# A change to a kernel

A Trainium2 kernel in raw Bass. Each change is traced through the code before it is run; then its result is given, and at the end why.

## The inputs

The reference program's inputs, by name, type and shape:

~~~text
x: float32 [2, 64, 64, 128]
L0_conv_w_qkv: float32 [128, 384]
L0_conv_pos_emb_h: float32 [127, 32]
L0_conv_pos_emb_w: float32 [127, 32]
L1_conv_w_in: float32 [128, 512]
L1_conv_conv_w: float32 [3, 3, 1, 256]
L1_conv_conv_b: float32 [256]
L1_conv_w_xproj: float32 [256, 40]
L1_conv_w_dt: float32 [8, 256]
L1_conv_b_dt: float32 [256]
L1_conv_A_log: float32 [256, 16]
L1_conv_D_param: float32 [256]
L1_conv_ln_w: float32 [256]
L1_conv_ln_b: float32 [256]
L1_conv_w_out: float32 [256, 128]
L2_attn_w_query: float32 [128, 128]
L2_attn_w_key: float32 [128, 128]
L2_attn_w_value: float32 [128, 128]
L2_ffn_sigma: float32 [16]
L2_ffn_phi: float32 [4096, 16]
L2_ffn_M_u: float32 [4, 3, 128, 128]
L2_ffn_M_phi_plus: float32 [4, 16, 128, 128]
L2_ffn_M_phi_minus: float32 [4, 16, 128, 128]
L2_ffn_log_weights: float32 [4]
L2_ffn_gumbel: float32 [4]
L3_attn_Wk: float32 [8, 64, 128]
L3_attn_Wq: float32 [8, 64, 128]
L3_attn_Wv: float32 [8, 128, 128]
L3_ffn_router_w: float32 [128, 8]
L3_ffn_router_b: float32 [8]
L3_ffn_expert_w: float32 [8, 128, 128]
L3_ffn_expert_b: float32 [8, 128]
~~~

## The kernel

This version passes the check below. Parts that the changes do not touch are left out, as marked.

~~~python
from contextlib import ExitStack
import concourse.bass as bass
from concourse import mybir
F32 = mybir.dt.float32
F32R = mybir.dt.float32r
ALU = mybir.AluOpType
ACT = mybir.ActivationFunctionType
AX = mybir.AxisListType
P = 128
BATCH = 2
SIDE = 64
L = SIDE * SIDE
TOK = BATCH * L
TW = 512
NT = TOK // TW
NTB = L // TW
KT = L // P
class Mem:
    def __init__(self, nc, stage):
        self.nc, self.stage, self.stack, self.blocks, self.held = nc, stage, ExitStack(), ExitStack(), []
# ... lines 21 to 32 left out
    def sb(self, name, shape, dtype=F32):
        return self.stack.enter_context(self.nc.sbuf_tensor(f"{self.stage}_{name}", shape, dtype))
    def ps(self, name, shape, dtype=F32):
        return self.stack.enter_context(self.nc.psum_tensor(f"{self.stage}_ps_{name}", shape, dtype))
    def sem(self, name):
        self.held.append(self.stack.enter_context(self.nc.semaphore(f"{self.stage}_sem_{name}")))
        return self.held[-1]
    def block(self):
        return self.blocks.enter_context(self.nc.Block())
class Chain:
    def __init__(self, eng, sem):
        self.eng, self.sem, self.n = eng, sem, 0
    def step(self, ins):
# ... lines 46 to 52 left out
def group_norm(nc, stage, x, xn, group_mean, eps, addend=None, x_sum=None):
    with Mem(nc, stage) as m:
        xs = m.sb("x", [P, TOK])
        more = m.sb("addend", [P, TOK]) if addend is not None else None
        xo = m.sb("xn", [P, TOK])
        added, sum_stored = m.sem("added"), m.sem("sum_stored")
# ... lines 59 to 66 left out
        rstd = m.sb("reciprocal", [P, BATCH, 1])
# ... lines 68 to 73 left out
        def _(sp):
# ... lines 75 to 79 left out
            if more is not None:
                sp.wait_ge(added, BATCH)
                sp.dma_start(x_sum, xs[:, :]).then_inc(sum_stored, 16)
                sp.wait_ge(sum_stored, 16)
            for b in range(BATCH):
                sp.wait_ge(normed, b + 1)
                sp.dma_start(xn[:, b * L:(b + 1) * L], xo[:, b * L:(b + 1) * L]).then_inc(stored, 16)
            sp.wait_ge(stored, 16 * BATCH)
        @block.vector
        def _(dve):
            own_chain = Chain(dve, own)
            dve.wait_ge(loaded, 16 * BATCH * (1 if more is None else 2))
            if more is not None:
                for b in range(BATCH):
                    part = slice(b * L, (b + 1) * L)
                    dve.tensor_tensor(xs[:, part], xs[:, part], more[:, part], ALU.add).then_inc(added, 1)
                dve.wait_ge(added, BATCH)
# ... lines 97 to 105 left out
            dve.tensor_tensor(mom[:, :, 1:2], msq[:, :, :], aggr[:, :, 1:2], ALU.add).then_inc(moments, 1)
# ... lines 107 to 110 left out
            dve.tensor_scalar(std[:, :, :], var[:, :, :], 0.0, eps, ALU.max, ALU.add).then_inc(variance, 1)
            dve.wait_ge(deviation, 1)
            own_chain.link(dve.reciprocal(rstd[:, :, :], var[:, :, :]))
            for b in range(BATCH):
                part = slice(b * L, (b + 1) * L)
                dve.tensor_scalar(xo[:, part], xs[:, part], grp[:, b, 0:1], rstd[:, b, 0:1], ALU.subtract, ALU.mult).then_inc(normed, 1)
# ... lines 117 to 125 left out
def layer_norm(nc, stage, x, xn, channel_mean, ident_in, eps):
    LOT = 4
    LOTS, COLS = NT // LOT, LOT * TW // P
    with Mem(nc, stage) as m:
        xs, xc, sq = m.sb("x", [P, TOK]), m.sb("centred", [P, TOK]), m.sb("square", [P, TOK])
        cm, ident = m.sb("channel_mean", [P, P]), m.sb("ident", [P, P])
# ... lines 132 to 141 left out
        def _(sp):
            sp.dma_start(cm[:, :], channel_mean).then_inc(weights, 16)
            sp.dma_start(ident[:, :], ident_in).then_inc(weights, 16)
# ... lines 145 to 147 left out
            for q in range(LOTS):
                part = slice(q * LOT * TW, (q + 1) * LOT * TW)
                sp.wait_ge(normed, (q + 1) * LOT)
                sp.dma_start(xn[:, part], xc[:, part]).then_inc(stored, 16)
# ... lines 152 to 197 left out
        def _(dve):
            dve.memset(epst[:, :], eps).then_inc(own, 1)
            def normalise(t):
                dve.wait_ge(spread, t + 1)
                dve.tensor_tensor(xc[:, at(t)], xc[:, at(t)], wide_ps[:, t % 2, :], ALU.mult).then_inc(normed, 1)
            def invert(q):
                dve.wait_ge(deviation, q + 1)
                dve.reciprocal(rstd[:, q, :], std[:, q, :]).then_inc(recip, 1)
            for t in range(NT):
# ... lines 207 to 209 left out
                dve.tensor_tensor(xc[:, at(t)], xs[:, at(t)], mean_ps[:, t % 2, :], ALU.subtract).then_inc(centred, 1)
                if t % LOT == 1 and t > LOT:
                    invert(t // LOT - 1)
                if t >= LOT + 2:
                    dve.wait_ge(squared, t - LOT - 1)
                    normalise(t - LOT - 2)
            invert(LOTS - 1)
# ... lines 217 to 260 stand in the diff
        def f(ap):
            return ap.bitcast(F32)
        @block.sync
# ... lines 264 to 270 stand in the diff
                    it = b * HEADS + h
                    sp.wait_ge(filled, it * JOBS + 1)
# ... lines 273 to 287 stand in the diff
                pe.wait_ge(image_in, it * 16 + 16)
                pe.wait_ge(w_in, it * 16 + 16)
                n = 0
# ... lines 291 to 297 stand in the diff
                        bank_free(n)
                        pe.matmul(ps[:, n % 4, :], w[:, part * P:(part + 1) * P], xs[:, t * TW:(t + 1) * TW],
                                  start=True, stop=True).then_inc(filled, 1)
                        n += 1
                for half in range(2):
                    bank_free(n)
                    for t in range(KT // 2):
                        tok = (half * KT // 2 + t) * P
                        ins = pe.matmul(ps[:, n % 4, t * D:(t + 1) * D], xs[:, tok:tok + P], w[:, 2 * P:2 * P + D],
# ... lines 307 to 309 left out
                for g in range(NTB):
                    bank_free(n)
                    for k in range(8):
                        x = 8 * g + k
                        ins = pe.matmul(ps[0:SIDE, n % 4, k * SIDE:(k + 1) * SIDE], eh[:, SIDE - 1 - x:2 * SIDE - 1 - x],
# ... lines 315 to 326 left out
                pe.wait_ge(copied, it * JOBS + JOBS)
                pe.wait_ge(taken, it * TAKEN + TAKEN)
                def max_unit(row, u, first=False):
                    bank, keys = ps[:, MAX0 + u % 2, :], slice(u % KC * TW, (u % KC + 1) * TW)
                    if u == 0:
                        pe.wait_ge(fetched, row + 1)
# ... lines 333 to 336 left out
                    pe.matmul(bank, rn[:, at], cells[:, keys], start=False, stop=True).then_inc(max_filled, 1)
                def turn(row):
                    pe.wait_ge(wide_ok, row + 1)
                    for k in range(QT):
                        ins = pe.matmul(ps[0:SIDE, MAX0, k * P:(k + 1) * P], mxw[:, k, :], ident[:, :], start=True, stop=True)
                    ins.then_inc(turned, 1)
                def score(row, queries, i, first=False):
                    if i == 0:
                        pe.wait_ge(shifted, row + 1)
                    if i >= 3:
                        pe.wait_ge(expd, row * KT + (i - 2))
                    elif i < 2 and not first:
                        pe.wait_ge(expd, row * KT + (i - 1))
                    o, keys = ps[:, i % 3, :], slice(i * P, (i + 1) * P)
# ... lines 351 to 372 stand in the diff
                                unit += 1
                            if i == KT - 5:
# ... lines 375 to 391 stand in the diff
                turn(row0)
                for i in range(2):
                    score(row0, slice(0, TW), i, first=True)
                attend(row0, 0, 0, head=True)
                pe.sem_inc(entered, 1)
                with pe.Fori(0, NTB // 2 - 1) as jj:
                    for k in (1, 2):
                        attend(row0 + jj * 2 + k, jj * (2 * TW) + k * TW, k % 2)
                attend(row0 + (NTB - 1), (NTB - 1) * TW, 1, tail=True)
        @block.scalar
        def _(act):
            act.wait_ge(cells_ok, 1)
            with act.Fori(0, BATCH * HEADS) as it:
                n = 0
                for part in range(2):
                    for t in range(NTB):
                        act.wait_ge(filled, it * JOBS + (n + 2))
                        cols, bank = slice(t * TW, (t + 1) * TW), n % 4
                        if part == 0:
                            act.activation(q32[:, cols], ps[0:D, bank, :], ACT.Copy)
                            act.activation(qs[:, cols], ps[:, bank, :], ACT.Copy).then_inc(copied, 1)
                        else:
                            act.activation(ks[:, cols], ps[:, bank, :], ACT.Copy, scale=SCALE).then_inc(copied, 1)
                        n += 1
# ... lines 416 to 422 stand in the diff
                    act.activation(r32[0:SIDE, g * TW:(g + 1) * TW], ps[0:SIDE, n % 4, :], ACT.Copy).then_inc(copied, 1)
                    n += 1
                for g in range(NTB):
                    act.wait_ge(filled, it * JOBS + (n + 2))
# ... lines 427 to 472 stand in the diff
                job0 = it * JOBS
                n = 0
                for t in range(NTB):
                    dve.wait_ge(copied, job0 + (n + 1))
                    cols, bank = slice(t * TW, (t + 1) * TW), n % 4
                    for s in (D, 3 * D):
                        ins = dve.tensor_tensor(qs[s:s + D, cols], ps[s:s + D, bank, :], f(qs[s:s + D, cols]), ALU.subtract)
                    ins.then_inc(taken, 1)
                    n += 1
                for t in range(NTB):
                    dve.wait_ge(copied, job0 + (n + 1))
                    cols, bank = slice(t * TW, (t + 1) * TW), n % 4
# ... lines 485 to 491 stand in the diff
                    n += 1
                for g in range(NTB):
                    dve.wait_ge(copied, job0 + (n + 1))
                    dst, src = (r[SIDE:P, :].rearrange("p (x y) -> p y x", y=SIDE)[:, 8 * g:8 * g + 8, :] for r in (rh, r32))
                    dve.tensor_copy(dst, src).then_inc(taken, 1)
                    n += 1
                assert n == JOBS
                def fetch(start):
                    dve.tensor_copy(qn[:, :], f(qs[:, start:start + TW]))
                    dve.tensor_copy(rn[:, :], f(rh[:, start:start + TW])).then_inc(fetched, 1)
                def shift(row, start):
# ... lines 503 to 505 left out
                    for u in range(UNITS):
                        dve.wait_ge(max_filled, row * UNITS + (u + 1))
                        dve.tensor_reduce(mx8[:, u // KC, u % KC:u % KC + 1], ps[:, MAX0 + u % 2, :], AX.X, ALU.max).then_inc(max_taken, 1)
                    dve.wait_ge(max_taken, row * UNITS + UNITS)
                    link(dve.tensor_reduce(mx[:, :], mx8[:, :, :], AX.X, ALU.max), 1)
                    dve.tensor_copy(mxw[:, :, :], mx[:, :].rearrange("p (t a) -> p t a", a=1).to_broadcast((P, QT, SIDE))).then_inc(wide_ok, 1)
                    dve.wait_ge(turned, row + 1)
                    cols = slice(start, start + TW)
                    link(dve.tensor_tensor(r32[0:SIDE, cols], r32[0:SIDE, cols], ps[0:SIDE, MAX0, :], ALU.subtract), 2)
                    link(dve.tensor_copy(rh[:, cols], r32[:, cols]), 3)
                    dve.tensor_tensor(rl[:, cols], r32[:, cols], f(rh[:, cols]), ALU.subtract).then_inc(shifted, 1)
# ... lines 517 to 529 stand in the diff
                dve.sem_inc(entered, 1)
                for j in range(NTB):
# ... lines 532 to 544 stand in the diff
CHUNKS = L // W
def in_chunks(steps):
    return steps.rearrange("p (q t) -> p q t", t=W)
def scan_order(image, direction):
    part, (step, _), base = list(image.ap[0]), image.ap[1], image.offset
# ... lines 550 to 553 left out
    last = base + (L - 1) * step
    strides = (SIDE, 1) if direction == 2 else (1, SIDE)
    return bass.AP(image.tensor, last, [part] + [[-s * step, SIDE] for s in strides])
def mamba_prepare(nc, stage, xn, gates, u_img, delta, du, bc, w_in, conv_w, conv_b, w_x, w_dt, b_dt, ident_in):
    PADW = SIDE + 2
    ROWS = TW // SIDE
# ... lines 560 to 580 left out
    with Mem(nc, stage) as m:
        xs, wi = m.sb("xn", [P, L]), m.sb("w_in", [P, 4 * P])
        cw, cb, bd = m.sb("conv_w", [P, INNER_TILES, 9]), m.sb("conv_b", [P, INNER_TILES]), m.sb("b_dt", [P, INNER_TILES])
        wx, wd, ident = m.sb("w_x", [P, INNER_TILES, 64 + RANK]), m.sb("w_dt", [RANK, INNER_TILES * P]), m.sb("ident", [P, P])
# ... lines 585 to 588 left out
        s, e, ln = m.sb("step", [P, L]), m.sb("exp", [P, L]), m.sb("log", [P, L])
# ... lines 590 to 593 left out
        ps = m.ps("all", [P, 8, TW])
# ... lines 595 to 603 left out
        def times_u(eng, g, d):
# ... lines 605 to 608 left out
            eng.tensor_tensor(dus[:, d % 2, :].rearrange("p (a c) -> p a c", c=SIDE), s[:, :].rearrange("p (a c) -> p a c", c=SIDE),
                              scan_order(xa[:, g % INNER_TILES, :], d), ALU.mult).then_inc(du_ok[d % 2], 1)
        @block.sync
        def _(sp):
            for dst, src in ((wi, w_in), (cw, conv_w), (cb, conv_b), (bd, b_dt), (wx, w_x), (wd, w_dt), (ident, ident_in)):
                sp.dma_start(dst[:], src).then_inc(const, 16)
            for b in range(BATCH):
                if b:
                    sp.wait_ge(filled, number["gate", b - 1, 1, last] + 1)
                sp.dma_start(xs[:, :], xn[:, b * L:(b + 1) * L]).then_inc(image_in, 16)
# ... lines 619 to 643 left out
        def _(pe):
            pe.wait_ge(const, 112)
            pe.wait_ge(diagonals, 18)
            for n, (kind, b, ct, t) in enumerate(plan):
# ... lines 648 to 658 left out
                elif kind == "conv":
                    pe.wait_ge(act_taken, act_number["inner", b, ct, last] + 1)
                    for tap in range(9):
                        src = padded[:, ROWS * t + tap // 3:ROWS * t + tap // 3 + ROWS, tap % 3:tap % 3 + SIDE]
# ... lines 663 to 675 left out
        def _(act):
            act.wait_ge(const, 112)
            act.wait_ge(border, 1)
            for kind, b, ct, t in act_jobs:
# ... lines 680 to 706 left out
                else:
                    if t == 0 and b:
                        act.wait_ge(filled, number["step", b - 1, 1, last] + 1)
                    ins = act.activation(rank[:, cols], bank[0:RANK, :], ACT.Copy)
                ins.then_inc(act_taken, 1)
                if kind == "rank" and t == last:
                    for k in range(INNER_TILES):
                        h = b * INNER_TILES + k
                        act.wait_ge(dve_taken, dve_number["step", b, k, last] + 1)
# ... lines 716 to 719 left out
                        act.activation(e[:, :], e[:, :], ACT.Exp, scale=-1.0).then_inc(expd, 1)
                        act.wait_ge(expd, h + 1)
                        act.activation(ln[:, :], e[:, :], ACT.Ln, bias=one[:, :]).then_inc(logged, 1)
        @block.vector
        def _(dve):
# ... lines 725 to 731 left out
            def convolve(b, ct, t):
# ... lines 733 to 739 left out
                for tap in range(9):
                    src = padded[:, ROWS * t + tap // 3:ROWS * t + tap // 3 + ROWS, tap % 3:tap % 3 + SIDE]
# ... lines 742 to 780 left out
def mamba_scan(nc, stage, delta, du, bc, ys, a_log, pick_in, ident_in):
# ... lines 782 to 784 left out
    with Mem(nc, stage) as m:
# ... lines 786 to 788 left out
        raw_pick, pick, ident = m.sb("raw_pick", [64, 32]), m.sb("pick", [64, 32], F32R), m.sb("ident", [P, P])
# ... lines 790 to 796 left out
        const, pick_ok, exp_a, a_ok = m.sem("const"), m.sem("pick_ok"), m.sem("exp_a"), m.sem("a_ok")
# ... lines 798 to 801 left out
        weighed, summed, y_taken, stored = m.sem("weighed"), m.sem("summed"), m.sem("y_taken"), m.sem("stored")
# ... lines 803 to 826 left out
        def _(pe):
# ... lines 828 to 830 left out
            with pe.Fori(0, GROUPS * CHUNKS // 2) as pair:
                for q in range(2):
                    it = pair * 2 + q
                    u0 = it * UNITS
                    def spread(dst, row):
                        ones = pick[:, row:row + 1].to_broadcast((64, P))
# ... lines 837 to 955 left out
def mamba_finish(nc, stage, x, x_out, ys, u_img, gates, d_param, ln_w, ln_b, w_out, inner_mean, eps):
    with Mem(nc, stage) as m:
        yd, acc = m.sb("direction", [P, 2, L]), m.sb("acc", [P, INNER_TILES, L])
# ... lines 959 to 966 left out
        const, x_in, own, eps_ok = m.sem("const"), m.sem("x_in"), m.sem("own"), m.sem("eps_ok")
        part_in, part_used = [m.sem("part_in0"), m.sem("part_in1")], m.sem("part_used")
        gate_in = [m.sem("gate_in0"), m.sem("gate_in1")]
        combined, meaned, centred, squared, varied, rooted, gated, outed, added, stored = (m.sem(n) for n in (
# ... lines 971 to 974 left out
        def _(sp):
            for dst, src in ((dp, d_param), (lw, ln_w), (lb, ln_b), (wo, w_out), (mean, inner_mean)):
                sp.dma_start(dst[:], src).then_inc(const, 16)
            for b in range(BATCH):
                for ct in range(INNER_TILES):
                    g = b * INNER_TILES + ct
                    for d in range(PARTS):
# ... lines 982 to 984 left out
                        src = in_chunks(u_img[b, ct]) if d == DIRS else ys[g * CHUNKS:(g + 1) * CHUNKS, d].rearrange("q p t -> p q t")
# ... lines 986 to 1078 left out
def full_attention(nc, stage, xn, x, x_out, wq, wk, wv, ident_in, first_in):
# ... lines 1080 to 1083 left out
    JOBS = 3 * NTB
    SLOTS = 8
    with Mem(nc, stage) as m:
        xs = m.sb("xn", [P, L])
        w = m.sb("w", [P, 3, P])
        ident, ones = m.sb("ident", [P, P]), m.sb("ones", [P, P])
# ... lines 1090 to 1097 left out
        pt = m.sb("probs", [P, SLOTS, TW])
        acc = m.sb("probs_sum", [P, 2, TW])
        inv, res, o = m.sb("inverse", [P, TW]), m.sb("x", [P, 2, TW]), m.sb("out", [P, 2, TW])
        ps = m.ps("all", [P, 8, TW])
        MAX0, OUT0, SUM = 3, 5, 7
        const, first_ok, ones_ok, entered = m.sem("const"), m.sem("first_ok"), m.sem("ones_ok"), m.sem("entered")
        image_in, filled, copied, taken, own = m.sem("image_in"), m.sem("filled"), m.sem("copied"), m.sem("taken"), m.sem("own")
        fetched = m.sem("fetched")
        max_filled, max_taken, wide_ok = m.sem("max_filled"), m.sem("max_taken"), m.sem("wide_ok")
        turned, shifted = m.sem("turned"), m.sem("shifted")
        scored, expd, weighed, added = m.sem("scored"), m.sem("expd"), m.sem("weighed"), m.sem("added")
        summed, inverted, scaled, done = m.sem("summed"), m.sem("inverted"), m.sem("scaled"), m.sem("done")
# ... lines 1110 to 1112 left out
        def f(ap):
            return ap.bitcast(F32)
# ... lines 1115 to 1134 left out
        def _(pe):
# ... lines 1136 to 1140 left out
            with pe.Fori(0, BATCH) as it:
# ... lines 1142 to 1171 left out
                def score(row, queries, slot, i, head=False):
                    if i == 0:
                        pe.wait_ge(shifted, row + 1)
                    if i >= 3:
                        pe.wait_ge(expd, row * KT + (i - 2))
                    elif i < 2 and not head:
                        pe.wait_ge(expd, row * KT + (i - 1))
                    bank, keys = ps[:, i % 3, :], slice(i * P, (i + 1) * P)
                    pe.matmul(bank, first[:, :], shift[:, slot, :], start=True, stop=False)
                    pe.matmul(bank, kh[:, keys], qh[:, queries], start=False, stop=False)
                    pe.matmul(bank, kh[:, keys], ql[:, queries], start=False, stop=False)
                    pe.matmul(bank, kl[:, keys], qh[:, queries], start=False, stop=True).then_inc(scored, 1)
                def finish(row, slot):
                    pe.wait_ge(added, row * KT + (KT + SLOTS))
                    pe.wait_ge(inverted, row + 1)
                    pe.matmul(ps[:, SUM, :], ones[:, :], acc[:, slot, :], start=True, stop=True).then_inc(summed, 1)
                def attend(row, start, slot, head=False, tail=False):
                    queries, following = bass.ds(start, TW), bass.ds(start + TW, TW)
# ... lines 1190 to 1224 left out
        def _(act):
            with act.Fori(0, BATCH) as it:
# ... lines 1227 to 1238 left out
                with act.Fori(0, NTB) as j:
                    tile0 = it * (NTB * KT) + j * KT
# ... lines 1241 to 1262 left out
        def _(dve):
# ... lines 1264 to 1269 left out
            with dve.Fori(0, BATCH) as it:
# ... lines 1271 to 1290 left out
                def divide(row, j):
                    slot = j % 2
# ... lines 1293 to 1310 left out
RANGES = 4
def spectral_prepare(nc, stage, xn, x, y0, u_tok, scales, logits_in, gumbel_in, sigma_in, m_u, ident_in, exchange_in, rank_in):
    TAPS, K = 3, 16
    with Mem(nc, stage) as m:
        pad = TAPS - 1
        xs = m.sb("xn", [P, BATCH, L + pad])
        y = m.sb("y", [P, TOK])
        ident, mu, mr = m.sb("ident", [P, P]), m.sb("m_u", [P, 4, TAPS * P]), m.sb("m_range", [P, RANGES, TAPS * P])
# ... lines 1319 to 1325 left out
        shifted, expd, rooted = m.sem("shifted"), m.sem("expd"), m.sem("rooted")
        turned, copied, ranged, auto, added, stored, scales_ok = (
# ... lines 1328 to 1421 left out
def spectral(nc, stage, u_tok, y0, y_out, scales_in, phi, m_phi):
    K, HALF = 16, L // 2
    CHUNKS, BLOCKS = HALF // TW, HALF // P
    ODD = HALF
    WIDTH = 2 * HALF + 1
    YJOBS = BATCH * CHUNKS * 2
    LINKS = 5 + 8
    with Mem(nc, stage) as m:
# ... lines 1430 to 1437 left out
        ps = m.ps("all", [P, 6, TW])
        loaded, u_in, u_split, own = m.sem("loaded"), m.sem("u_in"), m.sem("u_split"), m.sem("own")
        t_in, m_in, piece_done, matrices = m.sem("t_in"), m.sem("m_in"), m.sem("piece_done"), m.sem("matrices")
        convolved, taken, mixed, added, stored = (m.sem(n) for n in ("convolved", "taken", "mixed", "added", "stored"))
        block = m.block()
        def f(ap):
            return ap.bitcast(F32)
# ... lines 1445 to 1466 left out
        def _(pe):
            pe.wait_ge(u_split, 2)
            with pe.Fori(0, K // 2) as kk:
                for s in range(2):
                    k8, k1 = kk * 16 + s * 8, kk * 2 + s
                    job0, y0job = (kk * 2 + s) * 2 * YJOBS + 1, (kk * 2 + s) * YJOBS + 1
                    pe.wait_ge(piece_done, k8 + 9)
                    def conv(n):
                        b, c, par, kind = n // 16, n // 4 % 4, n // 2 % 2, n % 2
                        src = par if kind == 0 else 1 - par
                        t0 = 0 if kind == 0 else ODD + par
# ... lines 1478 to 1515 left out
        def _(dve):
# ... lines 1517 to 1546 left out
            def add(k, i):
# ... lines 1548 to 1566 left out
def linear_attention(nc, stage, xn, x, x_out, wk_t, wq, wv_t, ident_in):
    H, KQ = 8, 64
    with Mem(nc, stage) as m:
        xs, res = m.sb("xn", [P, TOK]), m.sb("x", [P, TOK])
        ident, wks, wvs = m.sb("ident", [P, P]), m.sb("wk", [P, H * KQ]), m.sb("wv", [P, H * P])
# ... lines 1572 to 1580 left out
        loaded, turned, copied, grammed = (m.sem(n) for n in ("loaded", "turned", "copied", "grammed"))
        gram_ok, kg_done, kg_ok, ktv_done, ktv_ok, mixed, mix_ok = (
            m.sem(n) for n in ("gram_ok", "kg_done", "kg_ok", "ktv_done", "ktv_ok", "mixed", "mix_ok"))
        outed, added, stored = m.sem("outed"), m.sem("added"), m.sem("stored")
        block = m.block()
        @block.sync
        def _(sp):
            for dst, src in ((ident, ident_in), (wks, wk_t), (wvs, wv_t), (wqs, wq), (xs, xn), (res, x)):
                sp.dma_start(dst[:], src).then_inc(loaded, 16)
            for b in range(BATCH):
                sp.wait_ge(added, NTB * (b + 1))
# ... lines 1592 to 1594 left out
        def _(pe):
            pe.wait_ge(loaded, 96)
            for b in range(BATCH):
                for t in range(KT + 1):
                    n = b * KT + t
                    if t < KT:
                        if n >= 4:
                            pe.wait_ge(copied, n - 3)
                        pe.transpose(tr_ps[:, n % 4, 0:P], xs[:, b * L + t * P:b * L + (t + 1) * P], ident[:, :]).then_inc(turned, 1)
                    if t >= 1:
                        u = n - 1
                        pe.wait_ge(copied, u + 1)
# ... lines 1607 to 1622 left out
                for t in range(NTB):
                    n = b * NTB + t
                    pe.wait_ge(copied, KT * (b + 1))
                    if n >= 4:
                        pe.wait_ge(added, n - 3)
                    pe.matmul(tr_ps[:, n % 4, :], mix[:, b, :], xs[:, n * TW:(n + 1) * TW], start=True, stop=True).then_inc(outed, 1)
                if b + 1 < BATCH:
                    pe.wait_ge(added, NTB * (b + 1))
        @block.vector
        def _(dve):
            dve.wait_ge(loaded, 96)
            for b in range(BATCH):
                for t in range(KT):
# ... lines 1636 to 1639 left out
                    dve.tensor_copy(xt[:, n % 4, :], tr_ps[:, n % 4, 0:P]).then_inc(copied, 1)
# ... lines 1641 to 1649 left out
                for t in range(NTB):
# ... lines 1651 to 1653 left out
                    dve.tensor_tensor(part, tr_ps[:, n % 4, :], part, ALU.add).then_inc(added, 1)
def experts(nc, stage, xn, x, out, router_w, router_b, expert_w, expert_b, ident_in, rank_in):
    E, BLK = 8, TOK // P
    GROUP = P // E
    with Mem(nc, stage) as m:
        xs, res = m.sb("xn", [P, TOK]), m.sb("x", [P, TOK])
        ident, rw, ew = m.sb("ident", [P, P]), m.sb("router_w", [P, E]), m.sb("expert_w", [P, E * P])
# ... lines 1661 to 1665 left out
        top1, top2, best, tot, inv = (m.sb(n, [P, BLK, 1]) for n in ("top1", "top2", "best", "total", "inverse"))
        acc, half_sum = m.sb("acc", [P, 4, P]), m.sb("even_experts", [P, 2, P])
# ... lines 1668 to 1671 left out
        logits, gated, shifted, expd, mixed, turned, accd, turned_ok = (
            m.sem(n) for n in ("logits", "gated", "shifted", "expd", "mixed", "turned", "accd", "turned_ok"))
        summed, cleared, bias_in = m.sem("summed"), m.sem("cleared"), m.sem("bias_in")
# ... lines 1675 to 1678 left out
        def _(sp):
            loads = ((ident, ident_in), (rw, router_w), (ew, expert_w), (rb, router_b),
                     (rank, rank_in), (xs, xn), (res, x))
            for dst, src in loads:
                sp.dma_start(dst[:], src).then_inc(loaded, 16)
# ... lines 1684 to 1686 left out
            for t in range(BLK):
                sp.wait_ge(accd, t + 1)
                sp.dma_start(out[t * P:(t + 1) * P, :], acc[:, t % 4, :]).then_inc(slot_stored[t % 4], 16)
# ... lines 1690 to 1714 left out
        def _(act):
            act.wait_ge(shifted, 1)
            act.activation(pr[:, :, :], rest[:, :, :], ACT.Exp).then_inc(expd, 1)
        @block.vector
        def _(dve):
# ... lines 1720 to 1730 left out
            dve.tensor_tensor(rest[:, :, :], pr[:, :, :], wide(best), ALU.subtract).then_inc(shifted, 1)
            dve.wait_ge(expd, 1)
# ... lines 1733 to 1746 left out
            dve.tensor_tensor(gate[:, :, :], gate[:, :, :], wide(inv), ALU.mult).then_inc(gated, 1)
            dve.wait_ge(turned, 1)
            dve.tensor_copy(gates_t[:, :, :], gt_ps[:, :].rearrange("p (c t) -> p c t", t=P)).then_inc(turned_ok, 1)
            for t in range(BLK):
# ... lines 1751 to 1753 left out
                odd, even = acc[:, t % 4, :], half_sum[:, t % 2, :]
                steps = (E + 1) * t
                dve.tensor_copy(odd, xt_ps[:, t % 2, 0:P]).then_inc(summed, 1)
                dve.tensor_scalar(even, ex_ps[:, t % 2, 0:P], gate[:, t, 0:1], None, ALU.mult).then_inc(summed, 1)
                for e in range(1, E):
                    part = odd if e % 2 else even
                    dve.wait_ge(summed, steps + e)
                    dve.scalar_tensor_tensor(part, ex_ps[:, t % 2, e * P:(e + 1) * P], gate[:, t, e:e + 1], part, ALU.mult, ALU.add).then_inc(summed, 1)
                dve.wait_ge(summed, steps + E + 1)
                dve.tensor_tensor(odd, odd, even, ALU.add).then_inc(accd, 1)
def block_layers(nc, a, out):
    def dram(name, *shape):
        return nc.dram_tensor(name, shape, F32, kind="Internal").ap()
    def act_map(name):
# ... lines 1768 to 1774 stand in the diff
    delta = dram("delta", BATCH * INNER_TILES, CHUNKS, P, W)
    du = dram("du", BATCH * INNER_TILES, CHUNKS, DIRS, P, W)
    bc = dram("bc", BATCH, CHUNKS, 64, W)
    ys = dram("ys", BATCH * INNER_TILES * CHUNKS, DIRS, P, W)
    mamba_prepare(nc, "m1", xn1, gates, u_img, delta.rearrange("g q p t -> g p q t"),
                  du.rearrange("g q d p t -> g p q d t"), bc.rearrange("b q p t -> b p q t"), a["w_in"], a["conv_w"],
                  a["conv_b"], a["w_x"], a["w_dt"], a["b_dt"], a["ident"])
    mamba_scan(nc, "m2", delta, du, bc, ys, a["a_log"], a["pick_parts"], a["ident"])
# ... lines 1783 to 1785 left out
    layer_norm(nc, "ln2", x2, xn2, a["channel_mean"], a["ident"], 1e-5)
    full_attention(nc, "l2", xn2, x2, x3, a["w_query"], a["w_key"], a["w_value"], a["ident"], a["first"])
    layer_norm(nc, "ln3", x3, xn3, a["channel_mean"], a["ident"], 1e-5)
    y0, u_tok, x4, scales = act_map("y0"), act_map("u_tok"), act_map("x4"), dram("scales", P, 68)
    spectral_prepare(nc, "s1", xn3, x3, y0, u_tok, scales, a["log_weights"], a["gumbel"], a["sigma"], a["m_u"],
                     a["ident"], a["exchange"], a["rank4"])
    spectral(nc, "s2", u_tok, y0, x4, scales, a["phi"], a["m_phi"])
    xn4, x5, xn5 = act_map("xn4"), act_map("x5"), act_map("xn5")
    layer_norm(nc, "ln4", x4, xn4, a["channel_mean"], a["ident"], 1e-5)
    linear_attention(nc, "l3", xn4, x4, x5, a["wk_t"], a["wq_heads"], a["wv_t"], a["ident"])
    layer_norm(nc, "ln5", x5, xn5, a["channel_mean"], a["ident"], 1e-5)
    experts(nc, "moe", xn5, x5, out, a["router_w"], a["router_b"], a["expert_w"], a["expert_b"], a["ident"], a["rank8"])
def layout(i):
    import numpy as np
    i = {name: np.asarray(v) for name, v in i.items()}
    eye = np.eye(P, dtype=np.float32)
    side, e32 = np.eye(SIDE, dtype=np.float32), np.eye(32, dtype=np.float32)
    def rows(v):
        return np.broadcast_to(v.reshape(1, -1), (P, v.size))
# ... lines 1805 to 1807 left out
    heads = [np.concatenate([np.tile(w[:, h * 32:h * 32 + 32], (1, 4)), np.tile(w[:, P + h * 32:P + h * 32 + 32], (1, 4)),
                             w[:, 2 * P + h * 32:2 * P + h * 32 + 32]], 1) for h in range(4)]
    w_x, filters = i["L1_conv_w_xproj"], i["L2_ffn_phi"].T
    first = np.zeros((P, P), np.float32)
    first[0] = 1
    return {
        "x": i["x"].reshape(TOK, P).T,
        "group_mean": np.kron(np.eye(P // 4, dtype=np.float32), np.full((4, 4), 0.25, np.float32)),
        "channel_mean": np.full((P, P), 1 / P, np.float32),
# ... lines 1817 to 1823 stand in the diff
        "w_in": i["L1_conv_w_in"], "conv_w": tiles(i["L1_conv_conv_w"].reshape(9, 2 * P).T), "conv_b": i["L1_conv_conv_b"].reshape(2, P).T,
        "w_x": tiles(np.concatenate([w_x[:, 8:40], w_x[:, 8:40], w_x[:, :8]], 1)), "w_dt": i["L1_conv_w_dt"],
        "b_dt": i["L1_conv_b_dt"].reshape(2, P).T, "a_log": tiles(i["L1_conv_A_log"]), "d_param": i["L1_conv_D_param"].reshape(2, P).T,
        "ln_w": i["L1_conv_ln_w"].reshape(2, P).T, "ln_b": i["L1_conv_ln_b"].reshape(2, P).T, "w_out": tiles(i["L1_conv_w_out"]),
        "w_query": i["L2_attn_w_query"], "w_key": i["L2_attn_w_key"], "w_value": i["L2_attn_w_value"],
        "log_weights": rows(i["L2_ffn_log_weights"]), "gumbel": rows(i["L2_ffn_gumbel"]), "sigma": rows(i["L2_ffn_sigma"]),
        "m_u": i["L2_ffn_M_u"].transpose(2, 0, 1, 3).reshape(P, 4, 3 * P),
        "phi": np.concatenate([np.zeros((16, 127), np.float32), filters[:, 0::2], np.zeros((16, 129), np.float32), filters[:, 1::2]], 1),
        "m_phi": np.stack([i["L2_ffn_M_phi_plus"], i["L2_ffn_M_phi_minus"]]).transpose(2, 3, 0, 1, 4).reshape(16 * P, 8 * P),
# ... lines 1833 to 1848 left out
~~~

## The check

Each version is built for the chip and then run in the instruction-level simulator with its race detector on. The run must end, and the outputs must be finite and agree with the reference within bounds. A version can fail by a data race, a semaphore race, a deadlock, NaN or inf, wrong values, a read of memory that it has not written, or a refusal by the build. The simulator fills memory that was never written with NaN and refuses most reads of bytes that still belong to an earlier tile.

## Change 1, to the kernel above

~~~diff
--- before.py
+++ after.py
@@ -217,44 +217,43 @@
             for t in range(NT - LOT - 2, NT):
                 dve.wait_ge(squared, t + 1)
                 normalise(t)
-def bias_attention(nc, stage, xn, att, w_heads, emb_h, emb_w, cells_in, ident_in, pick_in):
+def bias_attention(nc, stage, xn, att, w_heads, emb_h, emb_w, cells_in, ident_in):
     HEADS, D = 4, 32
     SCALE = 1.0 / float(D) ** 0.5
     QT, KC = TW // P, L // TW
     UNITS = QT * KC
     BLOCKS = HEADS * BATCH * NTB
     JOBS = 2 * NTB + 2 + 2 * NTB
-    SLOTS = 8
-    TAKEN = 4 * NTB
+    SLOTS, LAG = 8, 1
+    TAKEN = 4 * NTB + 2
     with Mem(nc, stage) as m:
         xs = m.sb("xn", [P, L])
         w = m.sb("w", [P, 2 * P + D])
         eh, ew = m.sb("emb_h", [D, 2 * SIDE - 1]), m.sb("emb_w", [D, 2 * SIDE - 1])
-        ident, pick, ones = m.sb("ident", [P, P]), m.sb("pick", [P, D]), m.sb("ones", [P, D])
+        ident = m.sb("ident", [P, P])
         cells = m.sb("cells", [P, L], F32R)
         qs, ks = m.sb("q_parts", [P, L], F32R), m.sb("k_parts", [P, L], F32R)
         q32 = m.sb("q", [D, L])
         r32 = m.sb("bias", [P, L])
         rh, rl = m.sb("bias_high", [P, L], F32R), m.sb("bias_low", [P, L], F32R)
         qn, rn = m.sb("q_of_maxima", [P, TW], F32R), m.sb("bias_of_maxima", [P, TW], F32R)
-        vv = m.sb("v", [P, KT, D])
+        vv = m.sb("v_parts", [P, KT, P], F32R)
         mx8, mx = m.sb("max_chunks", [P, QT, KC]), m.sb("max", [P, QT])
         mxw = m.sb("max_wide", [P, QT, SIDE])
         pt = m.sb("probs", [P, SLOTS, TW])
-        acc, odd_acc = m.sb("probs_sum", [P, 2, TW]), m.sb("odd_probs_sum", [P, TW])
-        osb = m.sb("out_parts", [P, TW])
-        inv, o32 = m.sb("inverse", [D, TW]), m.sb("out", [D, 2, TW])
+        ph, pl = m.sb("probs_high", [P, SLOTS, TW], F32R), m.sb("probs_low", [P, SLOTS, TW], F32R)
+        num, inv, o32 = m.sb("numerator", [D, TW]), m.sb("inverse", [D, TW]), m.sb("out", [D, 2, TW])
         ps = m.ps("all", [P, 8, TW])
-        MAX0, OUT, NUM, DEN = 3, 5, 6, 7
+        MAX0, OUT0 = 3, 5
         entered = m.sem("entered")
         const, cells_ok, ones_ok = m.sem("const"), m.sem("cells_ok"), m.sem("ones_ok")
         image_in, w_in = m.sem("image_in"), m.sem("w_in")
         filled, copied, taken, own = m.sem("filled"), m.sem("copied"), m.sem("taken"), m.sem("own")
         max_filled, max_taken, wide_ok = m.sem("max_filled"), m.sem("max_taken"), m.sem("wide_ok")
         turned, shifted = m.sem("turned"), m.sem("shifted")
-        fetched, odd_added = m.sem("fetched"), m.sem("odd_added")
-        scored, expd, weighed, added = m.sem("scored"), m.sem("expd"), m.sem("weighed"), m.sem("added")
-        parts_ok, summed, inverted = m.sem("parts_ok"), m.sem("summed"), m.sem("inverted")
+        fetched = m.sem("fetched")
+        scored, expd, weighed, low_ok = m.sem("scored"), m.sem("expd"), m.sem("weighed"), m.sem("low_ok")
+        quotient = m.sem("quotient")
         divided, stored = m.sem("divided"), [m.sem("stored0"), m.sem("stored1")]
         block = m.block()
         raw_cells = r32
@@ -264,7 +263,7 @@
         def _(sp):
             for s in stored:
                 sp.sem_inc(s, 16)
-            for dst, src in ((eh, emb_h), (ew, emb_w), (ident, ident_in), (pick, pick_in), (raw_cells, cells_in)):
+            for dst, src in ((eh, emb_h), (ew, emb_w), (ident, ident_in), (raw_cells, cells_in)):
                 sp.dma_start(dst[:], src).then_inc(const, 16)
             with sp.Fori(0, BATCH) as b:
                 with sp.Fori(0, HEADS) as h:
@@ -273,15 +272,15 @@
                     sp.dma_start(xs[:, :], xn[:, bass.ts(b, L)]).then_inc(image_in, 16)
                     sp.dma_start(w[:, :], w_heads[bass.ts(h, P), :]).then_inc(w_in, 16)
                     for j in range(NTB):
-                        sp.wait_ge(divided, it * NTB + j + 2)
+                        sp.wait_ge(divided, it * NTB + j + 3)
                         sp.dma_start(att[bass.ts(h, D), bass.ds(b * L + j * TW, TW)], o32[:, j % 2, :]).then_inc(stored[j % 2], 16)
             for s in stored:
                 sp.wait_ge(s, 8 * BLOCKS + 16)
         @block.tensor
         def _(pe):
             pe.sem_inc(filled, 1)
-            pe.sem_inc(summed, 1)
-            pe.wait_ge(const, 80)
+            pe.sem_inc(weighed, SLOTS)
+            pe.wait_ge(const, 64)
             pe.wait_ge(cells_ok, 1)
             pe.wait_ge(ones_ok, 1)
             with pe.Fori(0, BATCH * HEADS) as it:
@@ -291,7 +290,7 @@
                 def bank_free(k):
                     if k >= 4:
                         pe.wait_ge(copied, it * JOBS + (k - 3))
-                    if 4 <= k < 2 * NTB + 4:
+                    if 4 <= k < 2 * NTB + 6:
                         pe.wait_ge(taken, it * TAKEN + (k - 3))
                 for part in range(2):
                     for t in range(NTB):
@@ -351,22 +350,17 @@
                     pe.matmul(o, ks[:, keys], qs[:, queries], start=True, stop=False)
                     pe.matmul(o, cells[:, keys], rh[:, queries], start=False, stop=False)
                     pe.matmul(o, cells[:, keys], rl[:, queries], start=False, stop=True).then_inc(scored, 1)
-                def finish(row, slot, tail=False):
-                    pe.wait_ge(parts_ok, row + 1)
-                    pe.wait_ge(divided, row + 1)
-                    pe.matmul(ps[0:D, NUM, :], pick[:, :], osb[:, :], start=True, stop=True)
-                    pe.wait_ge(added, row * KT + (KT + SLOTS))
-                    ins = pe.matmul(ps[0:D, DEN, :], ones[:, :], acc[:, slot, :], start=True, stop=not tail)
-                    if tail:
-                        pe.wait_ge(odd_added, it * (KT // 2) + (KT // 2 + 1))
-                        ins = pe.matmul(ps[0:D, DEN, :], ones[:, :], odd_acc[:, :], start=False, stop=True)
-                    ins.then_inc(summed, 1)
+                def weigh(row, i, slot):
+                    pe.wait_ge(low_ok, row * KT + (i + 1 + SLOTS))
+                    if i == 0:
+                        pe.wait_ge(divided, row)
+                    o = ps[:, OUT0 + slot, :]
+                    pe.matmul(o, vv[:, i, :], ph[:, i % SLOTS, :], start=(i == 0), stop=False)
+                    pe.matmul(o, vv[:, i, :], pl[:, i % SLOTS, :], start=False, stop=(i == KT - 1)).then_inc(weighed, 1)
                 def attend(row, start, slot, head=False, tail=False):
                     queries, following = bass.ds(start, TW), bass.ds(start + TW, TW)
                     unit = 0
-                    for i in range(KT):
-                        if i == 2 and not head:
-                            finish(row - 1, 1 - slot)
+                    for i in range(KT + LAG):
                         if not tail:
                             while unit < UNITS and unit < (i - 5) * 1.7:
                                 max_unit(row + 1, unit)
@@ -375,17 +369,10 @@
                                 turn(row + 1)
                         if i + 2 < KT:
                             score(row, queries, i + 2)
-                        elif not tail and i == KT - 2:
-                            score(row + 1, following, 0)
-                        pe.wait_ge(expd, row * KT + (i + 1))
-                        if i == 0 and not head:
-                            pe.wait_ge(parts_ok, row)
-                        s = D * (i % 4)
-                        pe.matmul(ps[s:s + D, OUT, :], vv[:, i, :], pt[:, i % SLOTS, :], start=(i < 4), stop=(i >= KT - 4)).then_inc(weighed, 1)
-                    if tail:
-                        finish(row, slot, tail=True)
-                    else:
-                        score(row + 1, following, 1)
+                        elif not tail and i - (KT - 2) in (0, 1):
+                            score(row + 1, following, i - (KT - 2))
+                        if i >= LAG:
+                            weigh(row, i - LAG, slot)
                 row0 = it * NTB
                 for u in range(UNITS):
                     max_unit(row0, u, first=True)
@@ -416,7 +403,7 @@
                 for half in range(2):
                     act.wait_ge(filled, it * JOBS + (n + 2))
                     t0 = half * KT // 2
-                    act.activation(vv[:, t0:t0 + KT // 2, :], ps[:, n % 4, :].rearrange("p (t d) -> p t d", d=D), ACT.Copy).then_inc(copied, 1)
+                    act.activation(vv[:, t0:t0 + KT // 2, 0:D], ps[:, n % 4, :].rearrange("p (t d) -> p t d", d=D), ACT.Copy).then_inc(copied, 1)
                     n += 1
                 for g in range(NTB):
                     act.wait_ge(filled, it * JOBS + (n + 2))
@@ -427,46 +414,31 @@
                     act.activation(r32[SIDE:P, :].rearrange("p (x y) -> p y x", y=SIDE)[:, 8 * g:8 * g + 8, :],
                                    ps[SIDE:P, n % 4, :].rearrange("p (y x) -> p y x", x=SIDE), ACT.Copy).then_inc(copied, 1)
                     n += 1
-                def exponentials(row, tail=False):
+                def exponentials(row):
                     tile0 = row * KT
                     for i in range(KT):
                         act.wait_ge(scored, tile0 + (i + 1))
-                        if i >= SLOTS:
-                            act.wait_ge(weighed, tile0 + (i + 1 - SLOTS))
-                            if tail and i % 2:
-                                act.wait_ge(odd_added, it * (KT // 2) + ((i - SLOTS + 1) // 2 + 1))
-                        act.wait_ge(added, tile0 + (i + 1))
-                        act.activation(pt[:, i % SLOTS, :], ps[:, i % 3, :], ACT.Exp).then_inc(expd, 1)
-                act.wait_ge(odd_added, it * (KT // 2) + 1)
+                        act.wait_ge(low_ok, tile0 + (i + 1))
+                        act.activation(pt[:, i % SLOTS, :], ps[:, i % 3, :], ACT.Exp)
+                        act.wait_ge(weighed, tile0 + (i + 1))
+                        act.activation(ph[:, i % SLOTS, :], ps[:, i % 3, :], ACT.Exp).then_inc(expd, 1)
                 act.sem_inc(entered, 1)
-                with act.Fori(0, NTB - 1) as j:
+                with act.Fori(0, NTB) as j:
                     exponentials(it * NTB + j)
-                exponentials(it * NTB + (NTB - 1), tail=True)
         @block.gpsimd
         def _(pool):
-            pool.sem_inc(added, SLOTS)
-            pool.sem_inc(summed, 1)
-            def sum_up(row, slot, step=1):
-                for i in range(step, KT, step):
+            pool.sem_inc(low_ok, SLOTS)
+            with pool.Fori(0, BATCH * HEADS * NTB) as row:
+                for i in range(KT):
                     pool.wait_ge(expd, row * KT + (i + 1))
-                    if i == step:
-                        pool.wait_ge(summed, row + 1)
-                        pool.tensor_tensor(acc[:, slot, :], pt[:, 0, :], pt[:, i, :], ALU.add).then_inc(added, 2 * step)
-                    else:
-                        pool.wait_ge(added, row * KT + (i + SLOTS))
-                        pool.tensor_tensor(acc[:, slot, :], acc[:, slot, :], pt[:, i % SLOTS, :], ALU.add).then_inc(added, step)
-            with pool.Fori(0, BATCH * HEADS) as it:
-                with pool.Fori(0, NTB // 2 - 1) as pair:
-                    for slot in range(2):
-                        sum_up(it * NTB + pair * 2 + slot, slot)
-                sum_up(it * NTB + (NTB - 2), 0)
-                sum_up(it * NTB + (NTB - 1), 1, step=2)
+                    pool.wait_ge(weighed, row * KT + (i + 1))
+                    slot = i % SLOTS
+                    pool.tensor_tensor(pl[:, slot, :], pt[:, slot, :], f(ph[:, slot, :]), ALU.subtract).then_inc(low_ok, 1)
         @block.vector
         def _(dve):
-            dve.sem_inc(divided, 1)
-            dve.sem_inc(odd_added, 1)
-            dve.memset(ones[:, :], 1.0).then_inc(ones_ok, 1)
-            dve.wait_ge(const, 80)
+            dve.sem_inc(divided, 2)
+            dve.memset(f(vv[:, :, 2 * D:P]), 1.0).then_inc(ones_ok, 1)
+            dve.wait_ge(const, 64)
             dve.tensor_copy(cells[:, :], raw_cells[:, :]).then_inc(cells_ok, 1)
             dve.wait_ge(cells_ok, 1)
             with dve.Fori(0, BATCH * HEADS) as it:
@@ -485,7 +457,12 @@
                     dve.scalar_tensor_tensor(ks[SIDE:P, cols], ps[SIDE:P, bank, :], SCALE, f(ks[SIDE:P, cols]),
                                              ALU.mult, ALU.subtract).then_inc(taken, 1)
                     n += 1
-                n += 2
+                for half in range(2):
+                    dve.wait_ge(copied, job0 + (n + 1))
+                    t0 = half * KT // 2
+                    dve.tensor_tensor(vv[:, t0:t0 + KT // 2, D:2 * D], ps[:, n % 4, :].rearrange("p (t d) -> p t d", d=D),
+                                      f(vv[:, t0:t0 + KT // 2, 0:D]), ALU.subtract).then_inc(taken, 1)
+                    n += 1
                 for g in range(NTB):
                     dve.wait_ge(copied, job0 + (n + 1))
                     dve.tensor_copy(rh[0:SIDE, g * TW:(g + 1) * TW], r32[0:SIDE, g * TW:(g + 1) * TW]).then_inc(taken, 1)
@@ -517,13 +494,15 @@
                     if start + TW < L:
                         fetch(start + TW)
                 def divide(row, slot, uses):
-                    dve.wait_ge(weighed, row * KT + KT)
-                    dve.tensor_copy(osb[:, :], ps[:, OUT, :]).then_inc(parts_ok, 1)
-                    dve.wait_ge(summed, row + 3)
-                    dve.reciprocal(inv[:, :], ps[0:D, DEN, :]).then_inc(inverted, 1)
-                    dve.wait_ge(inverted, row + 1)
+                    o = ps[:, OUT0 + slot, :]
+                    dve.wait_ge(weighed, row * KT + (KT + SLOTS))
+                    dve.tensor_copy(num[:, :], o[0:D, :]).then_inc(quotient, 1)
+                    dve.reciprocal(inv[:, :], o[2 * D:3 * D, :]).then_inc(quotient, 1)
+                    dve.wait_ge(quotient, row * 3 + 1)
+                    dve.tensor_tensor(num[:, :], num[:, :], o[D:2 * D, :], ALU.add).then_inc(quotient, 1)
+                    dve.wait_ge(quotient, row * 3 + 3)
                     dve.wait_ge(stored[slot], uses * 16 + 16)
-                    dve.tensor_tensor(o32[:, slot, :], ps[0:D, NUM, :], inv[:, :], ALU.mult).then_inc(divided, 1)
+                    dve.tensor_tensor(o32[:, slot, :], num[:, :], inv[:, :], ALU.mult).then_inc(divided, 1)
                 dve.wait_ge(taken, it * TAKEN + TAKEN)
                 fetch(0)
                 shift(it * NTB, 0)
@@ -532,13 +511,6 @@
                     row = it * NTB + j
                     if j + 1 < NTB:
                         shift(row + 1, (j + 1) * TW)
-                    else:
-                        for i in range(3, KT, 2):
-                            dve.wait_ge(expd, row * KT + (i + 1))
-                            if i > 3:
-                                dve.wait_ge(odd_added, it * (KT // 2) + ((i + 1) // 2))
-                            dve.tensor_tensor(odd_acc[:, :], pt[:, 1, :] if i == 3 else odd_acc[:, :], pt[:, i % SLOTS, :],
-                                              ALU.add).then_inc(odd_added, 2 if i == 3 else 1)
                     divide(row, j % 2, it * (NTB // 2) + j // 2)
 INNER_TILES, STATES, RANK, DIRS = 2, 16, 8, 4
 W = 1024
@@ -1768,7 +1740,7 @@
         return dram(name, P, TOK)
     xn0, att = act_map("xn0"), act_map("att")
     group_norm(nc, "gn0", a["x"], xn0, a["group_mean"], 1e-5)
-    bias_attention(nc, "l0", xn0, att, a["w_heads"], a["emb_h"], a["emb_w"], a["cells"], a["ident"], a["pick_quarters"])
+    bias_attention(nc, "l0", xn0, att, a["w_heads"], a["emb_h"], a["emb_w"], a["cells"], a["ident"])
     x1, xn1, x2 = act_map("x1"), act_map("xn1"), act_map("x2")
     group_norm(nc, "gn1", a["x"], xn1, a["group_mean"], 1e-5, addend=att, x_sum=x1)
     gates, u_img = dram("gates", BATCH, INNER_TILES, P, L), dram("u_img", BATCH, INNER_TILES, P, L)
@@ -1817,7 +1789,6 @@
         "inner_mean": np.full((P, P), 1 / (INNER_TILES * P), np.float32),
         "ident": eye, "exchange": eye[::-1], "first": first,
         "cells": np.concatenate([np.repeat(side, SIDE, 1), np.tile(side, (1, SIDE))], 0),
-        "pick_quarters": np.tile(e32, (4, 1)),
         "pick_parts": np.concatenate([e32, e32], 0),
         "rank4": rows(np.arange(4, 0, -1).astype(np.float32)), "rank8": rows(np.arange(8, 0, -1).astype(np.float32)),
         "w_heads": np.concatenate(heads, 0), "emb_h": i["L0_conv_pos_emb_h"].T, "emb_w": i["L0_conv_pos_emb_w"].T,
~~~

### Trace

1. Hunks in order.
 - Setup: drops `pick_in`; `LAG = 1`; `TAKEN = 4 * NTB + 2`; `vv` becomes [P, KT, P] F32R; adds `ph`, `pl`, `num`; drops `pick`, `ones`, `acc`, `odd_acc`, `osb`; banks `MAX0, OUT0 = 3, 5`; adds `low_ok`, `quotient`.
 - Sync: four constant loads; the store waits `divided` at +3.
 - Tensor: `weighed` starts at 8; `const` 64; `bank_free` bound 2*NTB+6; `weigh` replaces `finish`.
 - Scalar: V into columns 0:D; two exponentials per tile.
 - Gpsimd: `pl = pt - ph`.
 - Vector: ones memset, V residual, new `divide`.
 - Call and layout: `pick_quarters` dropped.

2. Does the space fit? Per-partition bytes: eight tensors of 16384 (`xs, cells, qs, ks, q32, r32, rh, rl`) = 131072; `vv` 32*128*4 = 16384; `pt`, `ph`, `pl` 49152; `qn`, `rn` 4096; `num`, `inv` 4096; `o32` 4096. Subtotal 208896. Small: `w` 1152, `eh` and `ew` 508 each, `ident` 512, `mx8` 128, `mx` 16, `mxw` 1024 = 3848. Total 212744. The Trainium skill's SBUF page gives about 208 KiB usable, 212992. That leaves at most 248 bytes, or 224 if each tensor is rounded up to 32 bytes. The sum fits narrowly; any small reserve of the builder is not visible.

3. Constants: (`eh`, `ew`, `ident`, `raw_cells`) give 4*16 = 64, matching both `wait_ge(const, 64)` lines. `e32` still serves `pick_parts`. The call passes nine arguments after `nc` and stage short of none: the signature and call both end at `ident`.

4. Who writes `vv` before `weigh`? Columns 0:32 by the scalar copy (`copied`), 32:64 by the vector subtraction (`taken`), 64:128 by `memset(f(vv[:, :, 2 * D:P]), 1.0)` once (`ones_ok`). PE waits `ones_ok`, then `copied` at JOBS and `taken` at TAKEN. Later heads rewrite only 0:64. The rewrite follows `filled` from PE matmuls, which complete in program order after the last `weigh`. All 128 columns are written and protected. The value 1.0 is exact in any rounding.

5. Does the `taken` count agree? Q gives 8, K 8, V halves 2, and the two bias loops 8 + 8: 34 = 4*8+2. For PE job k the wait is k-3, meaning job k-4 taken. k=4 waits 1; k=18 waits 15; the bound makes k=21 wait 18, which is the second V half. From k=22 on only scalar copies read PSUM, and `copied` covers them. The vector loop now advances `n` by two inside the half loop, so `assert n == JOBS` still sees 34. This closes.

6. Probability slots. `low_ok` and `weighed` each start at 8. Row 0, i=0: scalar passes `low_ok >= 1`, writes `pt` slot 0, passes `weighed >= 1`, writes `ph`, and increments `expd` to 1. Pool waits `expd >= 1`, `weighed >= 1`, writes `pl`, `low_ok` 9. PE `weigh` waits 0+0+1+8 = 9. At i=8 scalar needs `low_ok` 9, so pool has read `pt` slot 0, and `weighed` 9, so PE has read `ph` and `pl` slot 0. At row 7, i=31, the same offsets hold with tile0=224. Is `pt` complete when only the second activation increments? ScalarE is strict FIFO, and the second activation's completion follows the first's; the tagged event orders the pool read.

7. Score banks. Both exponentials read bank i%3 before `expd`. `score(i)` for i>=3 waits `row*KT+i-2`, so job i-3 is finished. At a row change, i=0 waits all but job 31 (bank 0 was last used by job 30), and i=1 waits all 32 (bank 1 by job 31). i=2 reuses bank 2, last used by job 29, covered. At the next head, `weigh` of job 31 has waited `low_ok`, hence `expd`, so projections may reuse banks 0 to 2.

8. Does the lag deadlock? `attend` runs i=0..32. At i=0, score 2 and no weigh; i=1, score 3 waits `expd` 1, then weigh 0; i=30, `score(row+1, 0)` then weigh 29; i=31, `score(row+1, 1)` waits `expd` for job 31, which needs only weighed job 23, already issued; i=32, weigh 31. The next row's maxima reach 32 units by i=24 ((24-5)*1.7 = 32.3), and `turn` comes at i=27, so `shifted` can be met by i=30. The vector engine before that shift needs only `divide(row-1)`, whose 32 weighs are already issued. No cycle.

9. Output banks. `weigh` at i=0 waits `divided >= row`; the initial 2 means rows through row-2 are divided. Row 2 in bank 5 waits 2: row 0 must... correction: two initial counts plus rows divided must reach 2, which holds with none divided.

10. That correction is followed up: row 2 reuses bank 5 (slot 0), last read by `divide(row 0)`. `divided >= 2` is already true at start, so this wait alone does not protect row 0. Is another line closing it? Row 2's `score` waits `shifted >= 3`. The vector engine runs `divide(row 0)` at j=0, then `shift(row 2)` at j=1, whose `shifted` increment comes after the divide; VectorE is strict FIFO. So PE reaches `weigh(2, 0)` only after the reads of bank 5. In general `shift(r)` follows `divide(r-2)` within a head. For a new head's row 8, slot 0 was last used by row 6; `divide(6)` and `divide(7)` precede the vector engine's `taken` work of that head, and PE waits `taken` at TAKEN. Rows 8 and 9 are thus ordered too. The weak wait is redundant.

11. `divide`: `weighed >= row*32+40` means all 32 weighs of the row. `num` copy, reciprocal, then `quotient >= 3*row+1` for `num`, the add, `quotient >= 3*row+3`, the product. Three increments per row match. Rows 0:32 hold vh·p, 32:64 vl·p, 64:96 the sum of p, so the quotient is right. Operands: the add reads SBUF partition 0 and PSUM partition 32; the cross-quadrant restriction in the skill's VectorE page concerns two SBUF inputs. One PSUM tensor per instruction is legal. Overwriting `num` in the next row follows the earlier product on the same FIFO engine, which drains between operations. The store wait `it*NTB+j+3` is 2 initial plus j+1 rows; `stored` protects `o32`.

12. Pool operands `pl`, `pt`, `ph` are all SBUF, so GpSimd is legal. PE's accumulation opens with `start` at i=0 and stops on the `pl` matmul at i=31, one group per bank.

13. The riskiest new access is row 2's first write to bank 5, closed by `shifted` following the earlier divide in vector order. The remaining doubt is the narrow SBUF margin and the builder's view of the memset through an F32 view. The forecast is a pass.

Verdict before the run: it passes the check (chance of passing: 68 in 100).

### Result

The version failed with a data race.

~~~text
RaceCondition: Single-core race (core 0)
WRITE(l0_numerator) without proper synchronization with prior op READ(l0_numerator) which is DVE instruction #412, but this WRITE is only synchronized with DVE instructions through #411.
Prior Instruction I-4449 : DVE TensorTensor wait:S[l0_sem_stored0]>=R[DVE_tmp_4446] out=[dt.float32@l0_out_set:[[1024, 32], [1, 512]]] in=[dt.float32@l0_numerator_set:[[512, 32], [1, 512]], dt.float32@l0_inverse_set:[[512, 32], [1, 512]]] op=AluOpType.mult  update:S[l0_sem_divided]++1
Current Instruction I-4453 : DVE TensorCopy wait:S[l0_sem_weighed]>=R[DVE_tmp_4450] out=[dt.float32@l0_numerator_set:[[512, 32], [1, 512]]] in=[dt.float32@l0_ps_all_set+3072:[[4096, 32], [1, 512]]]  update:S[l0_sem_quotient]++1
~~~

## Trying a fix

The message sets the prior read of `num` (I-4449, the product that increments `divided`) against the current write of `num` (I-4453, the `tensor_copy` that waits on `weighed`). The write is synchronized with VectorE only through #411; the product is #412. `divide(row)` waits for `quotient` at `row * 3 + 3`, which counts the copy, reciprocal and add, but not the product. The next `divide` can start after that `weighed` wait without any wait for the product's completion. Step 11 relied on queue order and draining instead. The change's new `num` line set this off; `reciprocal` overwrites `inv`, the product's other input, with the same gap. A completion wait before both writes is needed. `divided` starts at 2, so all earlier rows make `row + 2`; waiting there covers both buffers and every head boundary.

~~~diff
--- before.py
+++ after.py
@@ -497,4 +497,5 @@
                     o = ps[:, OUT0 + slot, :]
                     dve.wait_ge(weighed, row * KT + (KT + SLOTS))
+                    dve.wait_ge(divided, row + 2)
                     dve.tensor_copy(num[:, :], o[0:D, :]).then_inc(quotient, 1)
                     dve.reciprocal(inv[:, :], o[2 * D:3 * D, :]).then_inc(quotient, 1)
~~~

At row 0 the initial 2 satisfies the wait; at row 1 it needs 3, supplied by row 0's product. The target always belongs to earlier work, so no cycle is added, and no buffer or count changes. The output-bank reads are already completed through `quotient` before a later `shifted`. A second fault may still be hidden in the slot handoffs or numerical bounds, but their counts agree, so a pass is likely. Chance of passing: 86 in 100.

The patched version passed the check.

The run confirms that the added `dve.wait_ge(divided, row + 2)` closes the reported race; the patched version was not run on a chip. It cures the fault and keeps the change. It orders the next `num` copy after the earlier product, which matters at j = 7, since elsewhere waits such as the one on `max_taken` inside `shift` already stand between. By the printed code a wait on `divided` in the last pass alone, before `divide`, should do too; that version was not run.

## Why change 1 failed

The message gives the deciding rule: an overwrite must be synchronized with the earlier read, even on one engine. Before the change `divide` waited `summed >= row + 3`, and `finish` waited `divided >= row + 1` before that increment, which ordered the overwrite of `inv`; `num` did not exist. The run shows that the check refuses this write after read; it does not show harm on a chip.

The trace in hindsight. Step 11 went wrong: "Overwriting `num` in the next row follows the earlier product on the same FIFO engine, which drains between operations." Issue order and the drain were taken as completion. The Trainium skill's VectorE page says the drain is a start-to-start gap, not a data-visibility fence.

Running j = 6 to j = 7 would have shown the place. There `if j + 1 < NTB` is false and the old `else` work is gone, so one `divide` directly follows another with no `shift` between. PE's own wait does not help: `weigh` of row 7 waits `divided >= 7`, which with two initial counts is five rows, 0 to 4.

Two smaller errors: step 3 counts nine arguments after `nc` and stage, where the call has seven. Step 9's "rows through row-2 are divided" should be through row - 3; step 9's own correction shows the wait to be weak, step 10 follows it up, and the order through `shifted` given there stands.

To carry over. When a change removes a handshake or adds a scratch buffer reused every pass, even on one engine, find a wait or an explicit drain before the next overwrite that covers the last reader's completion, a wait by its own increment or by one ordered after it, and trace the pass where the intervening work is skipped.
